# A change to a kernel

A Trainium2 kernel in raw Bass. Each change is traced through the code before it is run; then its result is given, and at the end why.

## The inputs

The reference program's inputs, by name, type and shape:

~~~text
x: float32 [4, 512, 128]
ctx_1024: float32 [4, 32, 128]
mask_BxSxS2_bf1: bool [4, 512, 32]
mask_BxS2_bf1: bool [4, 32]
mask_BxS2_ff1: float32 [4, 32]
L0_xattn_qkv_w: float32 [384, 128]
L0_xattn_qkv_b: float32 [384]
L0_xattn_sa_out_w: float32 [128, 128]
L0_xattn_sa_out_b: float32 [128]
L0_xattn_in_proj_w: float32 [384, 128]
L0_xattn_in_proj_b: float32 [384]
L0_xattn_mha_out_w: float32 [128, 128]
L0_xattn_mha_out_b: float32 [128]
L0_xattn_lin1_w: float32 [512, 128]
L0_xattn_lin1_b: float32 [512]
L0_xattn_lin2_w: float32 [128, 512]
L0_xattn_lin2_b: float32 [128]
L0_xattn_ln1_g: float32 [128]
L0_xattn_ln1_b: float32 [128]
L0_xattn_ln2_g: float32 [128]
L0_xattn_ln2_b: float32 [128]
L0_xattn_ln3_g: float32 [128]
L0_xattn_ln3_b: float32 [128]
L0_ffn_w_switch: float32 [128, 8]
L0_ffn_b_switch: float32 [8]
L0_ffn_w1: float32 [8, 128, 512]
L0_ffn_b1: float32 [8, 512]
L0_ffn_w2: float32 [8, 512, 128]
L0_ffn_b2: float32 [8, 128]
L1_xattn_Wq: float32 [128, 128]
L1_xattn_Wkv: float32 [128, 256]
L1_xattn_Wo: float32 [128, 128]
L1_ffn_slot_query: float32 [1, 16, 128]
L1_ffn_d_Wq: float32 [128, 128]
L1_ffn_d_Wk: float32 [128, 128]
L1_ffn_d_Wv: float32 [128, 128]
L1_ffn_d_Wo: float32 [128, 128]
L1_ffn_d_bq: float32 [128]
L1_ffn_d_bk: float32 [128]
L1_ffn_d_bv: float32 [128]
L1_ffn_d_bo: float32 [128]
L1_ffn_c_Wq: float32 [128, 128]
L1_ffn_c_Wk: float32 [128, 128]
L1_ffn_c_Wv: float32 [128, 128]
L1_ffn_c_Wo: float32 [128, 128]
L1_ffn_c_bq: float32 [128]
L1_ffn_c_bk: float32 [128]
L1_ffn_c_bv: float32 [128]
L1_ffn_c_bo: float32 [128]
L1_ffn_e_ln_g: float32 [16, 128]
L1_ffn_e_ln_b: float32 [16, 128]
L1_ffn_e_W1: float32 [16, 128, 512]
L1_ffn_e_b1: float32 [16, 512]
L1_ffn_e_Wg: float32 [16, 128, 512]
L1_ffn_e_bg: float32 [16, 512]
L1_ffn_e_W2: float32 [16, 512, 128]
L1_ffn_e_b2: float32 [16, 128]
L2_xattn_Wq: float32 [64, 128]
L2_xattn_Wk: float32 [64, 128]
L2_xattn_Wv: float32 [64, 128]
L2_xattn_Wout: float32 [128, 64]
L2_ffn_w_g: float32 [128, 8]
L2_ffn_c_fc: float32 [8, 128, 512]
L2_ffn_c_proj: float32 [8, 512, 128]
L3_xattn_wq: float32 [128, 128]
L3_xattn_bq: float32 [128]
L3_xattn_wk: float32 [128, 128]
L3_xattn_bk: float32 [128]
L3_xattn_wv: float32 [128, 128]
L3_xattn_bv: float32 [128]
L3_xattn_wo: float32 [128, 128]
L3_xattn_bo: float32 [128]
L3_ffn_router_w: float32 [8, 128]
L3_ffn_w1: float32 [8, 128, 256]
L3_ffn_b1: float32 [8, 256]
L3_ffn_w2: float32 [8, 256, 128]
L3_ffn_b2: float32 [8, 128]
~~~

## The kernel

This version passes the check below. Parts that the changes do not touch are left out, as marked.

~~~python
from contextlib import ExitStack
import numpy as np
import concourse.bass as bass
from concourse import mybir
ALU = mybir.AluOpType
ACT = mybir.ActivationFunctionType
AX = mybir.AxisListType
F32 = mybir.dt.float32
BF16 = mybir.dt.bfloat16
F32R = mybir.dt.float32r
U8 = mybir.dt.uint8
U32 = mybir.dt.uint32
P = 128
B = 4
S = 512
D = 128
NK = 32
C = S // P
E = 8
SE = 16
SLOTS = 16
EPS = 1e-5
CAP0 = int(0.5 * B * S / E)
CAP2 = int(2 * 1.25 * B * S / E)
CAP2 += CAP2 % 2
SKIP = 1e6
BIG = 1e30
ATT = {
    "L0": dict(H=8, nk=NK, dh=16, scale=16 ** -0.5),
    "L1": dict(H=2, nk=NK, dh=64, scale=64 ** -0.5),
    "CB": dict(H=16, nk=SLOTS, dh=8, scale=8 ** -0.5),
    "L2": dict(H=1, nk=NK, dh=64, scale=64 ** -0.5),
    "L3": dict(H=16, nk=NK, dh=8, scale=8 ** -0.5),
}
for _a in ATT.values():
    _a["PD"] = _a["H"] * _a["dh"]
    _a["R"] = _a["H"] * _a["nk"]
    _a["RB"] = min(P, _a["R"])
    _a["G"] = _a["R"] // _a["RB"]
    _a["hb"] = _a["RB"] // _a["nk"]
    _a["cpu"] = min(C, 512 // _a["R"])
    _a["nu"] = C // _a["cpu"]
    _a["at_once"] = 2
BY_DIM = ("L0", "CB", "L3")
BY_TOKEN = {"L0": (0, 1, 2, 3), "CB": (0, 1, 2, 3), "L3": (3,)}
def attention(n):
    a = ATT[n]
    return ([("score", n, u) for u in range(a["nu"])] + [("maxima", n)]
            + [("prob", n, g) for g in range(0, a["G"], a["at_once"])] + [("mix", n), ("turn", "mix" + n, D, None, None)])
def folded(n):
    return [("fscore", n), ("fsoft", n), ("turn", "soft", ATT[n]["H"], None, None), ("fout", n)]
def banks_used(q):
    return ATT[q[1]]["at_once"] if q[0] == "prob" else 1 if q[0] == "up" else 0
SEQ0 = [("stats", None, "x"), ("scale", "xn"), ("fuse",), ("turn", "xn", D, None, None), ("keys",), ("out", "L0so"),
        ("stats", "out", "r"), ("scale", "xn"), ("turn", "xn", D, "1", "mo"), ("heads",), ("project", "L0q"),
        *attention("L0"),
        ("out", "L0o"),
        ("stats", "out", "r"), ("scale", "xn"), ("turn", "xn", D, "2", "l2"), *[("up", f) for f in range(4)], ("down",),
        ("stats", "out", "r"), ("scale", "x3"), ("gain",), ("stats", "x3", "x"), ("scale", "xn"),
        ("turn", "xn", D, None, None), ("router", "wr0"),
        ("choose", "m0"), ("count", "m0"), ("place", "m0"), ("invert",)]
SEQ1 = [("stats", "m0", "x"), ("scale", "xn"), ("turn", "xn", D, None, None), *folded("L1"),
        ("stats", "out2", "x"), ("scale", "xn"), ("turn", "xn", D, None, "CB"), ("project", "Dk"), ("values",),
        ("dscore", 0), ("dscore", 1), ("dnorm",), ("dturn",), ("daverage",)]
SEQ2 = [("project", "CBq"), *attention("CB"), ("out", "CBo"),
        ("stats", "out", "x"), ("scale", "xn"), ("turn", "xn", D, None, None), *folded("L2"),
        ("stats", "out2", "x"), ("scale", "xs"), ("turn", "xs", D, None, None), ("router", "wr2"),
        ("choose", "m2"), ("count", "m2"), ("place", "m2")]
SEQ3 = [("sum",), ("stats", "m2", "x"), ("scale", "xn"), ("turn", "xn", D, None, "L3"), ("project", "L3q"), *attention("L3"),
# ... lines 70 to 75 stand in the diff
BUSY = 14
BUSY_RETURN = 40
EB_IN = 16 * (B + 2)
SENT = 16 * (2 * B * C + 2)
ROW_TURN = sum(q[0] == "turn" for q in SEQ0) - 1
ROW_SCALE = sum(q[0] == "scale" for q in SEQ0) - 1
WHOLE_TURN = sum(q[0] == "turn" for q in SEQ0 + SEQ1 + SEQ2) - 1
LAST_TURN = sum(q[0] == "turn" for q in SEQ0 + SEQ1 + SEQ2 + SEQ3) - 1
TURNS_TO_SLOTS = sum(q[0] == "turn" for q in SEQ0 + SEQ1)
ALL_TURNS = [q[1] for q in SEQ0 + SEQ1 + SEQ2 + SEQ3 if q[0] == "turn"]
MIX_TURN = {q[3:]: i for i, q in enumerate(ALL_TURNS) if q.startswith("mix")}
def tiles_of(k):
    return BY_TOKEN[ALL_TURNS[k][3:]] if ALL_TURNS[k].startswith("mix") else tuple(range(B))
def turns(k, t):
    return sum(len(tiles_of(i)) for i in range(k)) + sum(i <= t for i in tiles_of(k))
def wavefront(make, seq, late=None):
    stages = [make[name](*how) if name in make else None for name, *how in seq]
    for step in range(len(stages) + B - 1):
        order = list(reversed(range(B)))
        if late and 0 <= step - B + 1 < len(seq) and seq[step - B + 1][0] == late:
            order = order[1:] + order[:1]
        for t in order:
            if 0 <= step - t < len(stages) and stages[step - t]:
                stages[step - t](t)
SQUARES = [("L0v", 128), ("L0so", 128), ("L0q", 128), ("L0k", 128), ("L0mv", 128), ("L0o", 128),
           ("L0l1", 512), ("L0l2", 512),
           ("L1q", 128), ("L1k", 128), ("L1v", 128), ("L1o", 128),
           ("L2q", 128), ("L2k", 64), ("L2v", 64),
           ("L3q", 128), ("L3k", 128), ("L3v", 128), ("L3o", 128),
           ("Dq", 128), ("Dk", 128), ("Dv", 128), ("Do", 128),
           ("CBq", 128), ("CBk", 128), ("CBv", 128), ("CBo", 128),
           ("wr0", 8), ("wr2", 8), ("wr3", 8)]
COLUMNS = [("L0bv", 1), ("L0bq", 1), ("L0bk", 1), ("L0bl1", 4), ("L3bq", 1), ("L3bk", 1),
           ("Dbq", 1), ("Dbk", 1), ("Dbv", 1), ("CBbq", 1), ("CBbk", 1),
           ("m0b1", 32), ("m3b1", 16), ("g1", 1), ("b1", 1), ("g2", 1), ("b2", 1), ("sqT", 16),
           ("ctxT", 128)]
ROWS = [("so_b", 128), ("g1", 128), ("b1", 128), ("mo_b", 128), ("g2", 128), ("b2", 128),
        ("l2_b", 128), ("g3", 128), ("b3", 128), ("L0mvb", 128), ("L3vb", 128), ("L3ob", 128),
        ("CBvb", 128), ("CBob", 128), ("Dob", 128), ("sw_b", 8)]
CONSTS = [("ident", 128), ("tri", 128), ("ones", 128), ("first", 8), ("pair", 2 * B * C), ("base2", 8), ("tokid", 16), ("pos", 5), ("chunk", C), ("parity", 2)]
for _n, _a in ATT.items():
    CONSTS += [(_n + "_dim", _a["H"])]
for _n in BY_DIM:
    CONSTS += [(_n + "_of", ATT[_n]["hb"] * ATT[_n]["dh"])] if len(BY_TOKEN[_n]) < B else []
    CONSTS += [(_n + "_sel", ATT[_n]["hb"])]
NEGS = [(_n, ATT[_n]["R"]) for _n in BY_DIM]
QK = SE // 4
QT = P + B
def slot_row(e, b):
    return 32 * (e % 4) + B * (e // 4) + b
def slot_rows(a):
    out = np.zeros((P,) + a.shape[1:], np.float32)
    for e in range(SE):
        for b in range(B):
            out[slot_row(e, b)] = a[e]
    return out
def places(fields):
    at, out = 0, {}
    for name, n in fields:
        out[name] = (at, at + n)
        at += n
    return out, at
SQ_AT, SQ_N = places(SQUARES)
COL_AT, COL_N = places(COLUMNS)
ROW_AT, ROW_N = places(ROWS)
CON_AT, CON_N = places(CONSTS)
NEG_AT, NEG_N = places(NEGS)
ROW_1 = ROW_AT["b1"][1]
def constants():
    out = np.zeros((P, CON_N), np.float32)
    p = np.arange(P)
    out[:, slice(*CON_AT["ident"])] = np.eye(P)
    out[:, slice(*CON_AT["tri"])] = p[:, None] <= p[None, :]
    out[:, slice(*CON_AT["ones"])] = 1.0
    out[:, slice(*CON_AT["first"])] = E - np.arange(E)
    out[:, slice(*CON_AT["pair"])] = np.stack([p[:, None] + 0 * np.arange(B * C), 1 + np.arange(B * C) + 0 * p[:, None]], axis=2).reshape(P, 2 * B * C)
    out[:, slice(*CON_AT["base2"])] = CAP2 * np.arange(E) - 1 - SKIP
    out[:, slice(*CON_AT["tokid"])] = 2 * S * (np.arange(B * C) // C) + 2 * C * p[:, None] + np.arange(B * C) % C
# ... lines 154 to 172 left out
def build(nc, ins, out):
    ctx = ExitStack()
    with ctx:
# ... lines 176 to 334 left out
        idx_ready, sent = sem("idx_ready"), sem("sent")
        named_ready, inv_mm, rows_ready, rows_eb_out = sem("named_ready"), sem("inv_mm"), sem("rows_ready"), sem("rows_eb_out")
        r_ld = [sent, sem("r_ld1"), sem("r_ld2"), sem("r_ld3")]
# ... lines 338 to 407 left out
        EY_ALL = 2 * SE // 3 + QK
        PLACED = {"m0": dict(cap=CAP0, eg=2, ranks=1, whole=0), "m2": dict(cap=CAP2, eg=1, ranks=2, whole=1)}
        for a in PLACED.values():
            a["nb"] = a["cap"] // P
            a["n"] = E - a["whole"]
            a["steps"] = a["cap"] // P
            a["groups"] = a["n"] // a["eg"]
            a["gb"] = a["nb"] * a["eg"]
            a["pieces"] = 1 if a["cap"] <= 512 else 2
            a["N"] = a["cap"] // a["pieces"]
        def soft(name, t):
            return big[:, 0, t, 0:C * ATT[name]["R"]].rearrange("p (c h k) -> p c h k", c=C, h=ATT[name]["H"])
        def probs_T(t, c):
            return big[:, 2:4, t, :].rearrange("p g (c n) -> p g c n", c=C)[:, :, c, :]
        def moe_load(sp, name, w, F, done):
            for e in range(E):
                sp.dma_start(w[:, e, 0:F], ins[name + "w1"][e]).then_inc(done, 16)
                sp.dma_start(w[:, e, F:2 * F].rearrange("p (c n) -> p c n", n=D),
                             ins[name + "w2"][e].rearrange("(c p) n -> p c n", p=P)).then_inc(done, 16)
        whole_low = kr[:, :].rearrange("p (a n) -> p a n", a=2)
        whole_y = xn
        def diagonal(j):
            if j < 24:
                return ring_flat[:, E * 512 + B * D + P * j:E * 512 + B * D + P * (j + 1)]
            return kr_w[:, S + P * (j - 24):S + P * (j - 23)] if j < 28 else rz[:, P * (j - 28):P * (j - 27)]
        def stores(name, experts):
            before = 0 if name == "m0" else 16 * PLACED["m0"]["nb"] * E // 2
            return before + 16 * PLACED[name]["nb"] * experts
        @block.sync
        def _(sp):
            for t in range(B):
                sp.dma_start(x[:, C * t:C * t + C, :], ins["x"][t].rearrange("(c p) d -> p c d", p=P)).then_inc(ld_x[t], 16)
            sp.dma_start(row[:, 0:ROW_1], ins["row"][:, 0:ROW_1].to_broadcast([P, ROW_1])).then_inc(ld_r0, 16)
            sp.dma_start(sq[:, SQ_AT["L0q"][0]:SQ_AT["L0o"][1]], ins["sq"][:, SQ_AT["L0q"][0]:SQ_AT["L0o"][1]]).then_inc(ld_w, 16)
            sp.dma_start(row[:, ROW_1:], ins["row"][:, ROW_1:].to_broadcast([P, ROW_N - ROW_1])).then_inc(ld_r, 16)
            sp.dma_start(neg_in, ins["neg"]).then_inc(ld_r, 16)
            sp.dma_start(sq[:, SQ_AT["L0o"][1]:], ins["sq"][:, SQ_AT["L0o"][1]:]).then_inc(ld_w2, 16)
            sp.dma_start(wout2[:, :], ins["wout2"]).then_inc(ld_w2, 16)
            moe_load(sp, "m0", moe_w, 512, ld_m0)
            sp.wait_ge(zeroed, 1)
            for name, a in PLACED.items():
                nb = E * a["nb"]
                if name == "m2":
                    sp.dma_start(tok_d[name].rearrange("(p b) d -> p b d", b=nb), bc(zero[:, :], [P, nb, D + 1], [1])).then_inc(cleared, 16)
                nb = a["ranks"] * B * C
                sp.dma_start(res_d[name].rearrange("(p b) d -> p b d", b=nb), bc(zero[:, 0:D], [P, nb, D], [1])).then_inc(cleared, 16)
            sp.dma_start(mask_tok[:, :, :], ins["mask"].rearrange("b (c p) k -> p (b c) k", p=P)).then_inc(ld_s, 16)
            sp.dma_start(mask2[:, :, :], ins["mask2"].to_broadcast([P, B * NK]).rearrange("p (b k) -> p b k", b=B)).then_inc(ld_s, 16)
            sp.dma_start(mask3[:, :, :], ins["mask3"].to_broadcast([P, B * NK]).rearrange("p (b k) -> p b k", b=B)).then_inc(ld_s, 16)
            sp.dma_start(mask3c[:, :], ins["mask3c"]).then_inc(ld_s, 16)
            sp.dma_start(b2m0[:, :], ins["m0b2"]).then_inc(ld_s, 16)
            sp.dma_start(b2m3[:, :], ins["m3b2"]).then_inc(ld_s, 16)
            sp.dma_start(sqrow[:, :], ins["sqrow"]).then_inc(ld_s, 16)
            sp.dma_start(lng[:, :], ins["lng"]).then_inc(ld_s, 16)
            sp.dma_start(lnb[:, :], ins["lnb"]).then_inc(ld_s, 16)
            sp.dma_start(eb2[:, :], ins["eb2"]).then_inc(ld_s, 16)
            def slot_load(q):
                for j in range(3 * q, 3 * q + 3):
                    w = slot_unit(j)
                    if j < 2 * SE:
                        sp.dma_start(w, ins[("ew1", "ewg")[j // 4 % 2]][4 * (j // 8) + j % 4]).then_inc(ld_e[q % SLOT_BUFS], 16)
                    else:
                        sp.dma_start(w.rearrange("p (c n) -> p c n", c=4),
                                     ins["ew2"][j - 2 * SE].rearrange("(c p) n -> p c n", p=P)).then_inc(ld_e[q % SLOT_BUFS], 16)
            def rows_away():
                for t in range(B):
                    sp.wait_ge(tok_ready, 4 * ROW_TURN + t + 1)
                    sp.wait_ge(tok_act, 4 * ROW_SCALE + t + 1)
                    sp.dma_start(row_d[t * S:(t + 1) * S, :].rearrange("(c p) d -> p c d", p=P), xn[:, C * t:C * t + C, :]).then_inc(rows_eb_out, 16)
            def placed_traffic(name, k):
                a = PLACED[name]
                g0 = PLACED["m0"]["groups"]
                if name == "m2":
                    sp.wait_ge(sent, SENT)
                for g in range(a["groups"] if name == "m2" else 0):
                    if g >= 2:
                        sp.wait_ge(gT_s, g0 + g - 1)
                    rows = slice((a["whole"] + g) * a["gb"] * P, (a["whole"] + g + 1) * a["gb"] * P)
                    sp.dma_start(xg[:, g % 2, 0:a["gb"] * (D + 1)].rearrange("p (b d) -> p b d", d=D + 1),
                                 tok_d[name][rows, :].rearrange("(p b) d -> p b d", p=P)).then_inc(g_ld[g % 2], 16)
                for i in range(2):
                    sp.wait_ge(gy_st[i], stores(name, (a["n"] + 1 - i) // 2))
                for t in range(B):
                    if name == "m0":
                        sp.dma_start(yg0[:, C * t:C * t + C, :], res_d[name][t * S:(t + 1) * S, :].rearrange("(c p) d -> p c d", p=P)).then_inc(back[t], 16)
                    else:
                        sp.dma_start(yg[:, t, :, :, :].rearrange("p k c d -> p (k c) d"),
                                     res_d[name][2 * t * S:2 * (t + 1) * S, :].rearrange("(p a) d -> p a d", p=P)).then_inc(back[t], 16)
            for q in range(RING):
                slot_load(q)
            rows_away()
            placed_traffic("m0", 0)
            for q in range(RING, SLOT_BUFS):
                slot_load(q)
            sp.wait_ge(att_ready, B)
            sp.dma_start(eb1, ins["eb1"]).then_inc(rows_eb_out, 16)
            sp.dma_start(ebg, ins["ebg"]).then_inc(rows_eb_out, 16)
            for q in range(SLOT_BUFS, SE):
                sp.wait_ge(ey_use, q - SLOT_BUFS + 1)
                slot_load(q)
            sp.wait_ge(ey_use, EY_ALL)
            moe_load(sp, "m2", moe_w, 512, ld_m2)
            placed_traffic("m2", 1)
            moe_load(sp, "m3", w3, 256, ld_m3)
            for t in range(B):
                sp.wait_ge(y_used, E * B + t + 1)
                sp.dma_start(out[t].rearrange("(c p) d -> p c d", p=P), x[:, C * t:C * t + C, :]).then_inc(rows_eb_out, 16)
            sp.wait_ge(rows_eb_out, EB_IN + 16 * B)
        @block.tensor
        def _(pe):
            mm = nc.tensor.matmul
            n = dict(turn=0, proj=0, smax=0, att=0, blk=0, g=0, h=0, normed=0, after_average=0, mix=0)
            source = {"xn": xn, "xs": xs}
            wq = {"L0q": W("L0q"), "Dk": W("Dk"), "CBq": W("CBq"), "L3q": W("L3q")}
            wout = {"L0so": W("L0v"), "L0o": W("L0o"), "CBo": W("CBo"), "L3o": W("L3o")}
            wr = {k: W(k) for k in ("wr0", "wr2", "wr3")}
            def turn(src, width, affine, fold):
                k = n["turn"]
                n["turn"] += 1
                mixes = src.startswith("mix")
                normed = None if n["after_average"] or mixes else n["normed"] - 1
                n["after_average"] = 0
                def stage(t):
                    if t not in tiles_of(k):
                        return
                    if k == LAST_TURN:
                        keep_busy(ps[2 * t], BUSY_TURN[t])
                    pe.wait_ge(tok_ready, 4 * k + t + 1)
                    if normed is not None:
                        pe.wait_ge(tok_act, 4 * normed + t + 1)
                    if k == 0 and t == 0:
                        pe.wait_ge(ld_c, 16)
                    if k == 0 and t == B - 1:
                        pe.wait_ge(k_sb, 1)
                        pe.wait_ge(v_sb, 1)
                    for c in range(width if src == "soft" else C):
                        from_ = big[:, 0, t, cols(c)] if src == "soft" else source["xn" if mixes else src][:, C * t + c, 0:width]
                        last = nc.tensor.transpose(ps[2 * t][:, cols(c)], from_, ident)
                    last.then_inc(turned, 1)
                return stage
            def project(name):
                k = n["turn"] - 1
                n["proj"] += 1
                w = wq[name]
                width = w.shape[1]
                def stage(t):
                    pe.wait_ge(xT_ready, turns(k, t))
# ... lines 555 to 804 left out
                for i, (w, m) in enumerate((("L1k", P), ("L1v", P), ("L2k", 64), ("L2v", 64))):
                    last = mm(ps[0][0:m, cols(i)], W(w), keys_in, start=True, stop=True)
                last.then_inc(f_mm, 1)
                pe.wait_ge(f_sb, 1)
                low, high = slice(0, 64), slice(64, P)
                mm(ps[1][:, cols(0)], W("L1q")[low, :], kf_t[low, cols(0)], start=True, stop=True)
                mm(ps[5][:, cols(0)], W("L1q")[high, :], kf_t[high, cols(0)], start=True, stop=True)
                mm(ps[1][:, cols(1)], W("L2q")[low, :], kf_t[low, cols(1)], start=True, stop=True).then_inc(f_mm, 1)
            def fold_values():
                for b in range(B):
                    mm(ps[3][:, cols(b)], vf_t["L1"][:, b, :, :, :].rearrange("p c h k -> p (c h k)"), W("L1o"), start=True, stop=True)
                for b in range(B):
                    last = mm(ps[4][:, cols(b)], vf_t["L2"][:, b, :, :].rearrange("p c k -> p (c k)"), wout2[:, :], start=True, stop=True)
                last.then_inc(f_mm, 1)
            def count_second():
                nb = B * C
                for c in range(nb):
                    mm(ps[2][:, 0:(nb + 1) * E], ones[:, :], bc(oh[:, c, :], [P, nb + 1, E], [1]), start=c == 0, stop=False)
                pe.wait_ge(oh_ready, 2 * B + 1)
                o = ps[2][:, E:(nb + 1) * E]
                mm(o, tri[:, :], oh[:, nb:2 * nb, :].rearrange("p a b -> p (a b)"), start=False, stop=False)
                for c in range(nb - 1):
                    last = mm(o[:, (c + 1) * E:], ones[:, :], bc(oh[:, nb + c, :], [P, nb - 1 - c, E], [1]),
                              start=False, stop=c == nb - 2)
                last.then_inc(cum_mm, 1)
            def keep_busy(bank, times):
                for _ in range(times):
                    mm(bank[:, :], ones[:, :], bc(tri[:, :], [P, C, P], [1]), start=True, stop=True)
            def product(o, high, low, x_high_, x_low_):
                mm(o, high, x_high_, start=True, stop=False)
                mm(o, high, x_low_, start=False, stop=False)
                mm(o, low, x_high_, start=False, stop=True).then_inc(h_mm, 1)
            def whole_expert(loaded):
                pe.wait_ge(loaded, 32 * E)
                pe.wait_ge(split, 8)
                def hidden(t):
                    pe.wait_ge(low_ready, t + 1)
                    for f in range(4):
                        if t >= 1:
                            pe.wait_ge(h_act, n["h"] - 3)
                        product(ps[2 + f][:, :], w1_high["m2"][:, 0, cols(f)], w1_low["m2"][:, 0, cols(f)],
                                qTR[:, t, :], whole_low[:, t % 2, :])
                        n["h"] += 1
                    return n["h"]
                def results(t, units):
                    pe.wait_ge(h_act, units)
                    if t >= 2:
                        pe.wait_ge(gy_sb, done0["whole"] + t - 1)
                    for c in range(C):
                        for f in range(4):
                            last = mm(ps[6 + t % 2][:, cols(c)], hid[:, t % 2, f, cols(c)], moe_w[:, 0, 512 + P * f:512 + P * f + P],
                                      start=f == 0, stop=f == 3)
                    last.then_inc(gy_mm, 1)
                units = hidden(0)
                for t in range(B):
                    nxt = hidden(t + 1) if t + 1 < B else None
                    results(t, units)
                    units = nxt
            def placed(name, k, loaded, bias, prepares):
                a = PLACED[name]
                nb, gb, eg, N = a["nb"], a["gb"], a["eg"], a["N"]
                if name == "m2":
                    pe.wait_ge(idx_ready, 2 * B)
                    count_second()
                    pe.wait_ge(idx_ready, 2 * B + 1)
                if name == "m0":
                    mm(ps[2][:, 0:SLOTS], W("Dq"), V("sqT", 0, SLOTS), start=True, stop=True).then_inc(dq_mm, 1)
                    fold_weights()
                if name == "m2":
                    whole_expert(loaded)
                for att in prepares:
                    prepare(att, keys_in)
                if name == "m2":
                    pe.wait_ge(sent, SENT)
                    keep_busy(ps[7], BUSY // 2 + 2)
                g0, h0 = n["g"], n["h"]
                pe.wait_ge(loaded, 32 * E)
                if name == "m2":
                    pe.wait_ge(split, 8)
                def turn_group(g):
                    if name == "m2":
                        pe.wait_ge(g_ld[g % 2], 16 * (g // 2 + 1))
                    else:
                        pe.wait_ge(r_ld[g], 16 * gb)
                    if g >= 1:
                        pe.wait_ge(gT_s, g0 + g)
                    for b in range(gb):
                        last = nc.tensor.transpose(ps[b // 4][:, cols(b % 4)], xg[:, g % 2, b * (D + 1):b * (D + 1) + D] if name == "m2" else xg0[:, g * gb + b, :], ident)
                    last.then_inc(gT_m, 1)
                    n["g"] += 1
                def hidden(i, between=None):
                    g, e = i // eg, i + a["whole"]
                    pe.wait_ge(gT_s, g0 + g + 1)
                    at = (i % eg) * a["cap"]
                    if name == "m0" and i == 0:
                        pe.wait_ge(qblk_ready, 1)
                    for f in range(4):
                        if name == "m0" and i == 0 and f == 3:
                            pe.wait_ge(f_sb, 2)
                        if name == "m2" and i == 0 and f == 2:
                            turn_group(1)
                        for j in range(a["pieces"]):
                            u = n["h"] - h0
                            if u >= 4:
                                pe.wait_ge(h_act, n["h"] - 3)
                            tokens = slice(at + j * N, at + (j + 1) * N)
                            if name == "m2":
                                high, low = w1_high[name][:, e, cols(f)], w1_low[name][:, e, cols(f)]
                                product(ps[2 + u % 4][:, 0:N], high, low, xg_high[:, g % 2, tokens], xg_low[:, g % 2, tokens])
                            else:
                                mm(ps[2 + u % 4][:, 0:N], moe_w[:, e, cols(f)], xgT[:, g % 2, tokens],
                                   start=True, stop=True).then_inc(h_mm, 1)
                            n["h"] += 1
                        if between:
                            between(f)
                    if i % eg == eg - 1 and g + 2 < a["groups"]:
                        turn_group(g + 2)
                    return n["h"]
                def results(i, units, blocks=range(nb)):
                    e = i + a["whole"]
                    pe.wait_ge(h_act, units)
                    for b in blocks:
                        q = i * nb + b
                        if q >= 2 or name == "m2":
                            pe.wait_ge(gy_sb, done0[name] + q - 1)
                        o = ps[6 + q % 2][:, cols(0)]
                        for f in range(4):
                            last = mm(o, hid[:, i % 2, f, cols(b)], moe_w[:, e, 512 + P * f:512 + P * f + P],
                                      start=f == 0, stop=f == 3 and bias is None)
                        if bias is not None:
                            last = mm(o, ident[0:E, e:e + 1].to_broadcast([E, P]), bias[:, :], start=False, stop=True)
                        last.then_inc(gy_mm, 1)
                turn_group(0)
                units = hidden(0)
                if name == "m0":
                    turn_group(1)
                early = a["n"] - 2 if name == "m2" else a["n"]
                for i in range(early):
                    nxt = hidden(i + 1) if i + 1 < a["n"] else None
                    results(i, units)
                    units = nxt
                if name == "m0":
                    fold_values()
                else:
                    between = lambda f: results(early, units, (range(0, 2), range(2, 4), range(4, nb), ())[f])
                    results(early + 1, hidden(early + 1, between))
            def mix_product(e, t, f, bank):
# ... lines 952 to 1722 left out
        def _(pool):
# ... lines 1724 to 1753 left out
                if not fold:
                    return None
                def stage(t):
                    pool.wait_ge(tok_ready, 4 * k + t + 1)
                    pool.wait_ge(tok_act, 4 * normed + t + 1)
                    tt = slice(C * t, C * t + C)
                    over = lambda ap: bc(ap, [P, C, D], [1])
                    if fold in ("mo", "l2"):
                        if t == 0:
                            pool.wait_ge(ld_r, 32)
                            link(g_.tensor_tensor(ROW("b" + affine), ROW("b" + affine), ROW(fold + "_b"), ALU.add))
                        link(g_.tensor_tensor(r[:, tt, :], xn[:, tt, :], over(ROW("g" + affine)), ALU.mult))
                        i = g_.tensor_tensor(r[:, tt, :], r[:, tt, :], over(ROW("b" + affine)), ALU.add)
                    else:
                        i = g_.tensor_tensor(x[:, tt, :], x[:, tt, :], over(ROW(fold + "ob")), ALU.add)
                    i.then_inc(res_ready, 1)
                residual.append(stage)
                return None
            def scale(where):
                n["scale"] += 1
            def gain():
                k = n["scale"] - 1
                def stage(t):
                    pool.wait_ge(x3_dve, t + 1)
                    pool.wait_ge(tok_act, 4 * k + t + 1)
                    tt = slice(C * t, C * t + C)
                    g_.tensor_tensor(xn[:, tt, :], xn[:, tt, :], bc(ROW("g3"), [P, C, D], [1]), ALU.mult).then_inc(x3_gain, 1)
                return stage
            def up(f):
                if f == 0:
                    return residual.pop()
                if f != 1:
                    return None
                def stage(t):
                    tt = slice(C * t, C * t + C)
                    g_.tensor_tensor(x[:, tt, :], x[:, tt, :], bc(ROW("b3"), [P, C, D], [1]), ALU.add).then_inc(b3_in, 1)
                return stage
            def maxima(name):
                if name not in ("CB", "L3"):
                    return None
                mix, w, width, loaded = ("m2", moe_w, 512, ld_m2) if name == "CB" else ("m3", w3, 256, ld_m3)
                def stage(t):
                    if t == 0:
                        pool.wait_ge(loaded, 32 * E)
                    for e in (2 * t, 2 * t + 1):
                        link(g_.tensor_copy(w1_high[mix][:, e, :], w[:, e, 0:width]))
                        g_.tensor_tensor(w1_low[mix][:, e, :], w[:, e, 0:width], w1_high[mix][:, e, :].bitcast(F32),
                                         ALU.subtract).then_inc(split, 1)
                return stage
            def router(name):
                if name != "wr3":
                    return None
                def stage(t):
                    pool.wait_ge(x_high, B + t + 1)
                    g_.tensor_tensor(xnR[:, t, :], xT[:, t, :], qTR[:, t, :].bitcast(F32), ALU.subtract).then_inc(x_low, 1)
                return stage
            def choose(name):
                def stage(t):
                    pool.wait_ge(oh_ready, t + 1)
                    tt = slice(C * t, C * t + C)
                    g_.tensor_tensor(named[:, tt, :, :], bc(oh[:, tt, :], [P, C, 2, E], [2]),
                                     bc(K("pair")[:, 2 * C * t:2 * C * t + 2 * C].rearrange("p (c j) -> p c j", j=2), [P, C, 2, E], [3]),
                                     ALU.mult).then_inc(named_ready, 1)
                return stage if name == "m0" else None
            def gather():
                pool.wait_ge(rows_ready, 1)
                pool.wait_ge(rows_eb_out, 16 * B)
                for e in range(E):
                    g_.indirect_dma_start(out=xg0[:, e, :], out_offset=None, in_=row_d,
                                          in_offset=bass.IndirectOffsetOnAxis(ap=rows_at[:, e:e + 1], axis=0), bounds_check=B * S - 1,
                                          oob_is_err=False).then_inc(r_ld[e // 2], 16)
# ... lines 1825 to 1830 stand in the diff
            def place(name):
                k = 0 if name == "m0" else 1
                if name == "m0":
                    return None
                def stage(t):
                    if t == 0:
                        pool.wait_ge(cleared, 48)
                    pool.wait_ge(idx_ready, 4 * k + t + 1)
                    for c in range(C * t, C * t + C):
                        send(name, c)
                return stage
            def repeat(name, keys):
                a = ATT[name]
                k = KV[name]
                if k >= 1:
                    pool.wait_ge(v_mm, k)
                g_.tensor_copy(rep[:, :, 0:a["RB"]].rearrange("p b (h k) -> p b h k", h=a["hb"]),
                               bc(keys, [P, B, a["hb"], a["nk"]], [2])).then_inc(kv_rep, 1)
            def keys_by_heads(name):
                a = ATT[name]
                k = KV[name]
                PD, H, nk = (a[i] for i in ("PD", "H", "nk"))
                pool.wait_ge(k_sb, k + 1)
                for b in range(B):
                    i = g_.tensor_tensor(KB[name][0:PD, b, :].rearrange("p (h k) -> p h k", h=H),
                                     bc(kts[0:PD, b * nk:(b + 1) * nk], [PD, H, nk], [1]),
                                     bc(K(name + "_dim")[0:PD, :], [PD, H, nk], [2]), ALU.mult)
                i.then_inc(kb_ready, 1)
            def values_by_heads(name):
                a = ATT[name]
                k = KV[name]
                PD, H, RB, G, dh = (a[i] for i in ("PD", "H", "RB", "G", "dh"))
                pool.wait_ge(v_sb, k + 1)
                sel = K(name + "_sel")[0:RB, :]
                over = lambda ap: ap.rearrange("p b (g h d) -> p (b g) h d", h=a["hb"], d=dh)
                if name == "L3":
                    link(g_.tensor_tensor(over(VB[name]), over(vr[:, :, :]), bc(sel, [P, B * G, a["hb"], dh], [1, 3]), ALU.mult))
                    for b in BY_TOKEN["L3"]:
                        g_.tensor_copy(VZ[name][:, VZ_AT[name](b), :, 0:32], VB[name][:, b, :].rearrange("p (g n) -> p g n", g=G))
                else:
                    for b in range(B):
                        g_.tensor_tensor(VZ[name][:, b, :, 0:a["hb"] * dh].rearrange("p g (h d) -> p g h d", h=a["hb"]),
                                         vr[:, b, :].rearrange("p (g h d) -> p g h d", g=G, h=a["hb"]), bc(sel, [P, G, a["hb"], dh], [1, 3]), ALU.mult)
                nz = VZ[name].shape[1]
                g_.tensor_copy(VZ[name][:, :, :, a["hb"] * dh:], bc(sel, [P, nz, G, a["hb"]], [1, 1])).then_inc(kv_ready, 1)
            def by_heads(name):
                keys_by_heads(name)
                values_by_heads(name)
            def heads():
                return residual.pop()
            def project(name):
                return residual.pop() if name in ("Dk", "L3q") else None
            def keys():
                def stage(t):
                    if t == 0:
                        by_heads("L0")
                return stage
            make = dict(keys=keys, heads=heads, project=project, gain=gain, choose=choose, place=place, stats=stats, scale=scale, turn=turn, up=up, maxima=maxima, router=router)
            def deliver(name, seen):
                a = PLACED[name]
                for i in range(a["n"]):
                    for b in range(a["nb"]):
                        pool.wait_ge(gy_sb, done0[name] + i * a["nb"] + b + 1)
                        at = (40 if seen else 0) + (i + a["whole"]) * a["nb"] + b
                        g_.indirect_dma_start(out=res_d[name], out_offset=bass.IndirectOffsetOnAxis(ap=dest[:, at:at + 1], axis=0),
                                              in_=ysb[:, i % 2, cols(b)], in_offset=None, bounds_check=a["ranks"] * B * S - 1,
                                              oob_is_err=False).then_inc(gy_st[i % 2], 16)
            g_.memset(zero[:, 0:D], 0.0)
            g_.memset(zero[:, D:D + 1], SKIP).then_inc(zeroed, 1)
            g_.memset(attT[:, :], 0.0).then_inc(zeroed, 1)
            g_.memset(half[:, :], -0.5).then_inc(minus_half, 1)
            pool.wait_ge(minus_half, 1)
            pool.wait_ge(ld_c, 32)
            repeat("L0", heads_in)
            wavefront(make, SEQ0)
            gather()
            deliver("m0", 0)
            wavefront(make, SEQ1)
            pool.wait_ge(turned, turns(TURNS_TO_SLOTS - 1, B - 1))
            g_.memset(hTm[:, :], 0.0).then_inc(slot_zero, 1)
            pool.wait_ge(o_var, 1)
            rstd_of(P, 0, 1, o_rstd)
            pool.wait_ge(slot_rows, 1)
            g_.memset(uTm[:, :, :], 0.0).then_inc(slot_zero, 1)
            pool.wait_ge(slot_rows, 6)
            repeat("CB", oT[:, :, :])
            by_heads("CB")
            repeat("L3", heads_in)
            wavefront(make, SEQ2)
            pool.wait_ge(idx_ready, 2 * B + 1)
            for j in range(B * C, 2 * B * C):
                send("m2", j)
            pool.wait_ge(sent, SENT)
            by_heads("L3")
            deliver("m2", 1)
            wavefront(make, SEQ3)
def kernel(**inputs):
    import concourse.bacc as _bacc
    from concourse.bass_utils import run_bass_kernel_spmd as _run
    i = {k: np.asarray(v) for k, v in inputs.items()}
    T = lambda a: a.T
    rows_of = lambda a: np.concatenate([a[j * P:(j + 1) * P] for j in range(a.shape[0] // P)], axis=1)
    qkv, inp = i["L0_xattn_qkv_w"], i["L0_xattn_in_proj_w"]
    wkv = i["L1_xattn_Wkv"]
    squares = {
        "L0v": qkv[256:384], "L0so": T(i["L0_xattn_sa_out_w"]), "L0q": T(inp[0:128]), "L0k": T(inp[128:256]),
        "L0mv": T(inp[256:384]), "L0o": T(i["L0_xattn_mha_out_w"]), "L0l1": T(i["L0_xattn_lin1_w"]),
        "L0l2": rows_of(T(i["L0_xattn_lin2_w"])),
        "L1q": T(i["L1_xattn_Wq"]), "L1k": wkv[:, 0:128], "L1v": wkv[:, 128:256], "L1o": i["L1_xattn_Wo"],
        "L2q": np.concatenate([i["L2_xattn_Wq"], np.zeros((64, D), np.float32)]), "L2k": T(i["L2_xattn_Wk"]), "L2v": T(i["L2_xattn_Wv"]),
        "L3q": T(i["L3_xattn_wq"]), "L3k": T(i["L3_xattn_wk"]), "L3v": T(i["L3_xattn_wv"]), "L3o": T(i["L3_xattn_wo"]),
        "Dq": i["L1_ffn_d_Wq"], "Dk": i["L1_ffn_d_Wk"], "Dv": i["L1_ffn_d_Wv"], "Do": i["L1_ffn_d_Wo"],
        "CBq": i["L1_ffn_c_Wq"], "CBk": i["L1_ffn_c_Wk"], "CBv": i["L1_ffn_c_Wv"], "CBo": i["L1_ffn_c_Wo"],
        "wr0": i["L0_ffn_w_switch"], "wr2": i["L2_ffn_w_g"], "wr3": T(i["L3_ffn_router_w"]),
    }
    on_p = lambda a: a.reshape(-1, P).T
    ib = i["L0_xattn_in_proj_b"]
    columns = {
        "L0bv": on_p(i["L0_xattn_qkv_b"][256:384]), "L0bq": on_p(ib[0:128]), "L0bk": on_p(ib[128:256]),
        "L0bl1": on_p(i["L0_xattn_lin1_b"]), "L3bq": on_p(i["L3_xattn_bq"]), "L3bk": on_p(i["L3_xattn_bk"]),
        "Dbq": on_p(i["L1_ffn_d_bq"]), "Dbk": on_p(i["L1_ffn_d_bk"]), "Dbv": on_p(i["L1_ffn_d_bv"]),
        "CBbq": on_p(i["L1_ffn_c_bq"]), "CBbk": on_p(i["L1_ffn_c_bk"]),
        "m0b1": on_p(i["L0_ffn_b1"]), "m3b1": on_p(i["L3_ffn_b1"]),
        "g1": on_p(i["L0_xattn_ln1_g"]), "b1": on_p(i["L0_xattn_ln1_b"]),
        "g2": on_p(i["L0_xattn_ln2_g"]), "b2": on_p(i["L0_xattn_ln2_b"]),
        "sqT": T(i["L1_ffn_slot_query"][0]), "ctxT": T(i["ctx_1024"].reshape(B * NK, D)),
    }
    rows = {
        "so_b": i["L0_xattn_sa_out_b"], "g1": i["L0_xattn_ln1_g"], "b1": i["L0_xattn_ln1_b"],
        "mo_b": i["L0_xattn_mha_out_b"], "g2": i["L0_xattn_ln2_g"], "b2": i["L0_xattn_ln2_b"],
        "l2_b": i["L0_xattn_lin2_b"], "g3": i["L0_xattn_ln3_g"], "b3": i["L0_xattn_ln3_b"],
        "L0mvb": ib[256:384], "L3vb": i["L3_xattn_bv"], "L3ob": i["L3_xattn_bo"],
        "CBvb": i["L1_ffn_c_bv"], "CBob": i["L1_ffn_c_bo"], "Dob": i["L1_ffn_d_bo"], "sw_b": i["L0_ffn_b_switch"],
    }
    bits = lambda a: a.view(np.uint8)
    m3 = i["mask_BxS2_ff1"]
    given = {
        "x": i["x"], "con": constants(), "neg": head_signs(),
        "sq": np.concatenate([squares[k] for k, _ in SQUARES], axis=1), "wout2": T(i["L2_xattn_Wout"]),
        "col": np.concatenate([columns[k] for k, _ in COLUMNS], axis=1),
        "row": np.concatenate([rows[k] for k, _ in ROWS])[None, :],
        "mask": bits(i["mask_BxSxS2_bf1"]),
        "mask2": bits(i["mask_BxS2_bf1"].reshape(1, B * NK)),
        "mask3": m3.reshape(1, B * NK), "mask3c": np.concatenate([m3.T] * 4, axis=0),
        "m0b2": i["L0_ffn_b2"], "m3b2": np.concatenate([i["L3_ffn_b2"]] * (B * C), axis=0),
        "eb1": slot_rows(i["L1_ffn_e_b1"]), "ebg": slot_rows(i["L1_ffn_e_bg"]), "eb2": slot_rows(i["L1_ffn_e_b2"]),
        "sqrow": slot_rows(i["L1_ffn_slot_query"][0]), "lng": slot_rows(i["L1_ffn_e_ln_g"]), "lnb": slot_rows(i["L1_ffn_e_ln_b"]),
        "m0w1": i["L0_ffn_w1"], "m0w2": i["L0_ffn_w2"], "m2w1": i["L2_ffn_c_fc"], "m2w2": i["L2_ffn_c_proj"],
        "m3w1": i["L3_ffn_w1"], "m3w2": i["L3_ffn_w2"],
        "ew1": i["L1_ffn_e_W1"], "ewg": i["L1_ffn_e_Wg"], "ew2": i["L1_ffn_e_W2"],
    }
    nc = _bacc.Bacc("TRN2", target_bir_lowering=False, num_devices=1)
    arrays, ins = {}, {}
    for name, a in given.items():
        a = np.ascontiguousarray(a)
        arrays[f"in_{name}"] = a
        ins[name] = nc.dram_tensor(f"in_{name}", a.shape, mybir.dt.from_np(a.dtype), kind="ExternalInput").ap()
    out = nc.dram_tensor("out_x", (B, S, D), F32, kind="ExternalOutput").ap()
    build(nc, ins, out)
    got = _run(nc, [arrays], core_ids=[0])
    return got.results[0]["out_x"]
~~~

## The check

Each version is built for the chip and then run in the instruction-level simulator with its race detector on. The run must end, and the outputs must be finite and agree with the reference within bounds. A version can fail by a data race, a semaphore race, a deadlock, NaN or inf, wrong values, a read of memory that it has not written, or a refusal by the build. The simulator fills memory that was never written with NaN and refuses most reads of bytes that still belong to an earlier tile.

## Change 1, to the kernel above

~~~diff
--- before.py
+++ after.py
@@ -70,6 +70,7 @@
         ("out", "L3o"), ("stats", "out", "x"), ("scale", "xn"), ("turn", "xn", D, None, None), ("router", "wr3"), ("gap",), ("first",)]
 AHEAD = 2 * B
 LEAD = 6
+IN_FLIGHT = 3
 BUSY_TURN = (4, 5, 5, 4)
 NORM_X3 = 4
 ACT_SHARE = 2
@@ -1825,6 +1826,8 @@
                 pool.wait_ge(rows_ready, 2)
                 pool.wait_ge(cleared, 48)
             def send(name, j):
+                if j >= IN_FLIGHT:
+                    pool.wait_ge(sent, SENT - 16 * (2 * B * C - (j - IN_FLIGHT + 1)))
                 g_.indirect_dma_start(out=tok_d[name], out_offset=bass.IndirectOffsetOnAxis(ap=to_slot[:, j:j + 1], axis=0),
                                       in_=xs[:, j % (B * C), :], in_offset=None, bounds_check=E * PLACED[name]["cap"] - 1,
                                       oob_is_err=False).then_inc(sent, 16)
~~~

### Trace

1. The diff, in order.
 - Hunk 1 adds the Python constant `IN_FLIGHT = 3`; it touches no memory.
 - Hunk 2 adds, in `send` on the gpsimd queue, `pool.wait_ge(sent, SENT - 16 * (2 * B * C - (j - IN_FLIGHT + 1)))` for j >= 3. It touches semaphore `sent` only. The DMA, its source `xs`, its offsets `to_slot` and its target `tok_d` are unchanged.

2. Who increments `sent`. `r_ld = [sent, sem("r_ld1"), ...]`, and `gather` does `.then_inc(r_ld[e // 2], 16)`, so e = 0 and 1 add 32 to it. Each `send` adds 16. B*C = 16, so j runs 0..31 and the sends add 512. The total is 544, and `SENT = 16 * (2 * 16 + 2)` = 544. The constants agree.

3. Thresholds. The expression is 544 - 16 * (32 - (j - 2)) = 32 + 16 * (j - 2).
 - j = 3: 48, meant as gather (32) plus send 0.
 - j = 16: 256, meant as gather plus sends 0 to 13.
 - j = 31: 496, meant as gather plus sends 0 to 28.
 The arithmetic has no off-by-one, and the intent is at most three transfers outstanding.

4. Could the wait never be met? Before j = 3 the sends 0, 1, 2 are issued, so `sent` can reach 80 >= 48. Before j = 31 sends 0 to 30 are issued, reaching 528 >= 496. `place` returns None for "m0". For "m2" stage t sends c = 4t..4t+3; the wavefront runs one given stage at step s + t, so t ascends and j runs 0..15. The later loop `range(B * C, 2 * B * C)` gives 16..31. Increments come from transfers already issued, so no cycle of waits arises.

5. Could the other readers of `sent` be upset? PE waits `r_ld[0]` for 32 in the m0 `turn_group`, where both gather increments are needed. The sends come after `deliver("m0", 0)`, whose `gy_sb` waits need results computed from that gather. The 32 is therefore complete before send 0. The waits on `SENT` in `placed`, `placed_traffic` and the pool need the full total of 544. These close.

6. Is the new wait tied to definite increments? At j = 3 the value starts at 32, and three indirect DMAs are outstanding, each adding up to 16. The threshold of 48 needs 16 out of a possible 48. The Trainium skill's DMA page says a DMA's semaphore counts engines that finish independently. It also says that two DMAs in flight sharing one semaphore can let a wait pass before the earlier one has landed, because the later one's increments fill the count. Here sends 1 and 2 can supply the increments meant to be send 0's.

7. Could issue on one Pool queue order them? The same page states that completion is not FIFO per issuing engine, and that two DMAs through one engine are not ordered in their writes. At j = 4 the threshold is 64, with up to four sends issued (0 to 3). Only the sum is known, so the two needed completions may be any mix of them. The same holds at j = 16 (256 against a possible 288) and at j = 31 (496 against 528). Every one of the 29 added waits is a partial count over an open set of transfers.

8. Do the printed waits next to it have this shape? `gy_st[i % 2]`, `g_ld[g % 2]`, `ld_e[q % SLOT_BUFS]`, `back[t]` and four `r_ld` entries separate outstanding transfers by semaphore. `cleared` at 48 counts all three DMAs, and `rows_eb_out` at 16 * B counts all four row stores. `sent` was waited on at the gather's full 32 and at the grand total. `pe.wait_ge(ld_c, 16)` against 32 elsewhere may be a partial wait; its producers are in the left-out lines, so it settles nothing.

9. Does a data hazard follow? The sends write `tok_d["m2"]` after `cleared`, and its readers on SP wait for full `SENT`. No access depends on which send the new wait identifies, so the extra waits only delay issue. Data and values stay as before; the sole exposure is the ambiguity of the semaphore.

10. Weighing. Deadlock, wrong constants, memory hazards and illegal operands close. What remains is a wait at 48, first reached at j = 3, that increments of sends 0, 1 or 2 can meet in any combination. It is present on every schedule. The race detector is expected to report it at that first wait, unless it treats completions on one Pool queue as ordered, which the skill does not support.

Verdict before the run: it fails with a semaphore race (chance of passing: 17 in 100).

### Result

The version failed with a semaphore race.

~~~text
SemaphoreRace: Pool (I-6396) waits for semaphore $127 sent >= 48, which can be met by Pool (I-6387) (incremented it to 48) and also by Pool (I-6393) (incremented it to 80): on hardware the wait may pass after either.
~~~

## Trying a fix

Step 6 found this. Pool I-6396 is the added wait at j = 3. I-6387, which brings `sent` to 48, is send 0; I-6393, which brings it to 80, is send 2. A wait must count every send issued, so the three go in batches.

~~~diff
--- before.py
+++ after.py
@@ -1827,6 +1827,6 @@
                 pool.wait_ge(cleared, 48)
             def send(name, j):
-                if j >= IN_FLIGHT:
-                    pool.wait_ge(sent, SENT - 16 * (2 * B * C - (j - IN_FLIGHT + 1)))
+                if j and j % IN_FLIGHT == 0:
+                    pool.wait_ge(sent, SENT - 16 * (2 * B * C - j))
                 g_.indirect_dma_start(out=tok_d[name], out_offset=bass.IndirectOffsetOnAxis(ap=to_slot[:, j:j + 1], axis=0),
                                       in_=xs[:, j % (B * C), :], in_offset=None, bounds_check=E * PLACED[name]["cap"] - 1,
~~~

At j = 3, 6, up to 30 the wait asks for 32 + 16 * j, which is the gather and every send issued so far: 80 first, 512 last. Later increments are ordered after the wait, so none can stand in. At most three sends stay outstanding, every wait can be met, and the total of 544 is unchanged. No semaphore or buffer is added. The remaining risk is a fault elsewhere that the first message hid. Chance of passing: 93 in 100.

The patched version passed the check.

The run confirms that full counts at j = 3, 6, up to 30 remove the race in the simulator; it was not run on a chip. The patch cures the fault and keeps the limit of three. It gives up the sliding overlap: each batch drains before the next send. "A wait must count every send issued" is too strong: with a semaphore per open send, a wait could count its own send alone.

## Why change 1 failed

The rule that decides the case is in the DMA page of the Trainium skill: completion is not FIFO per issuing engine, and two in-flight DMAs on one semaphore can satisfy a wait early. An increment that a wait does not count is safe when it is ordered after the wait or after the increments that it counts.

Before the change, the printed waits on the sends asked for the full `SENT` of 544, which no subset of them can reach.

On a chip the early pass would only loosen pacing. The kernel without these waits passes the check, and every printed user of the sends waits for the full `SENT`.

The trace in hindsight. The forecast of a semaphore race was right. Steps 6 and 7 decided it and hold. The recounts hold too: total 544, thresholds 48, 256 and 496, reachable values 80, 288 and 528, and 29 added waits. The result settles the doubt in step 10: the checker does not treat the increments of `sent` by these sends, all on the Pool queue, as ordered at this wait. Step 8 left `pe.wait_ge(ld_c, 16)` open because its producers are left out, and rightly drew nothing from it. The patched version keeps the total of 544 and replaces the 29 waits with 10 at full counts.

To carry over. When a wait is added to limit how many DMAs are in flight, check whether its threshold is below the sum of all increments that any queue may have issued on that semaphore by the time the wait passes; if so, later transfers can meet it, even from one queue, unless they are ordered after the ones it counts.
